# Windowed attention: band mask merged into one strip and applied on VectorE inside the row-maximum pass; score and exponential steps issued per tile instead of per head

A Trainium2 kernel in raw Bass, reviewed for correctness before it was run.

## The reference

~~~python
import numpy as np
import jax
import jax.numpy as jnp
def _softmax(x, axis=-1):
    return jax.nn.softmax(x, axis=axis)
def _gelu(x):
    return jax.nn.gelu(x, approximate=True)
def _silu(x):
    return jax.nn.silu(x)
def _sigmoid(x):
    return jax.nn.sigmoid(x)
def _layernorm(x, axis=-1, eps=1e-05):
    m = jnp.mean(x, axis=axis, keepdims=True)
    v = jnp.var(x, axis=axis, keepdims=True)
    return (x - m) / jnp.sqrt(v + eps)
def _scatter_add(tgt, idx, src, axis=0):
    return tgt.at[idx].add(src)
def _segment_sum(src, seg, n):
    return jax.ops.segment_sum(src, seg, n)
kernel_name = 'mk_seq_preln_d2_jaxref_r4_888953'
def setup_inputs(seed: int=0):
    np.random.seed(seed)
    _w = jnp.asarray
    def _L0_attn_setup():
        import jax, jax.numpy as jnp
        import numpy as np
        import math
        B, N, E, D = (4, 2048, 256, 64)
        key = jax.random.key(seed)
        kx, kq, kk, kv, ko = jax.random.split(key, 5)
        x = jax.random.normal(kx, (B, N, E), dtype=jnp.float32)
        wq = jnp.sign(jax.random.normal(kq, (D, E), dtype=jnp.float32)) / math.sqrt(E)
        wk = jnp.sign(jax.random.normal(kk, (D, E), dtype=jnp.float32)) / math.sqrt(E)
        wv = jnp.sign(jax.random.normal(kv, (D, E), dtype=jnp.float32)) / math.sqrt(E)
        wo = jnp.sign(jax.random.normal(ko, (E, D), dtype=jnp.float32)) / math.sqrt(D)
        return {'x': x, 'wq': wq, 'wk': wk, 'wv': wv, 'wo': wo}
    _L0_attn_in = _L0_attn_setup()
    def _L0_ffn_setup():
        import jax, jax.numpy as jnp
        import numpy as np
        HIDDEN = 256
        N_EXPERTS = 8
        TOP_K = 2
        INTER = 352
        N_SHARED = 2
        SCALE = 1.0
        key = jax.random.key(seed)
        ks = jax.random.split(key, 9)
        s_h = 1.0 / np.sqrt(HIDDEN)
        s_i = 1.0 / np.sqrt(INTER)
        x = jax.random.normal(ks[0], (2, 512, HIDDEN), dtype=jnp.float32)
        gate_w = jax.random.uniform(ks[1], (N_EXPERTS, HIDDEN), jnp.float32, -s_h, s_h)
        wg = jax.random.uniform(ks[2], (N_EXPERTS, HIDDEN, INTER), jnp.float32, -s_h, s_h)
        wu = jax.random.uniform(ks[3], (N_EXPERTS, HIDDEN, INTER), jnp.float32, -s_h, s_h)
        wd = jax.random.uniform(ks[4], (N_EXPERTS, INTER, HIDDEN), jnp.float32, -s_i, s_i)
        si = INTER * N_SHARED
        s_si = 1.0 / np.sqrt(si)
        swg = jax.random.uniform(ks[5], (HIDDEN, si), jnp.float32, -s_h, s_h)
        swu = jax.random.uniform(ks[6], (HIDDEN, si), jnp.float32, -s_h, s_h)
        swd = jax.random.uniform(ks[7], (si, HIDDEN), jnp.float32, -s_si, s_si)
        return {'x': x, 'gate_w': gate_w, 'wg': wg, 'wu': wu, 'wd': wd, 'swg': swg, 'swu': swu, 'swd': swd}
    _L0_ffn_in = _L0_ffn_setup()
    def _L1_attn_setup():
        import jax, jax.numpy as jnp
        import numpy as np
        EMB = 256
        HEADS = 16
        WINDOW = 128
        key = jax.random.key(seed)
        ks = jax.random.split(key, 9)
        B, N = (2, 512)
        s = 0.02
        f32 = jnp.float32
        return {'x': jax.random.normal(ks[0], (B, N, EMB), dtype=f32), 'Wq': jax.random.normal(ks[1], (EMB, EMB), dtype=f32) * s, 'bq': jnp.zeros((EMB,), dtype=f32), 'Wk': jax.random.normal(ks[2], (EMB, EMB), dtype=f32) * s, 'bk': jnp.zeros((EMB,), dtype=f32), 'Wv': jax.random.normal(ks[3], (EMB, EMB), dtype=f32) * s, 'bv': jnp.zeros((EMB,), dtype=f32), 'Wp': jax.random.normal(ks[4], (EMB, EMB), dtype=f32) * s, 'bp': jnp.zeros((EMB,), dtype=f32)}
    _L1_attn_in = _L1_attn_setup()
    def _L1_ffn_setup():
        import jax, jax.numpy as jnp
        import numpy as np
        D = 256
        H = 1024
        E = 8
        B, N = (2, 512)
        key = jax.random.key(seed)
        ks = jax.random.split(key, 5)
        x = jax.random.normal(ks[0], (B, N, D), dtype=jnp.float32)
        W1 = jax.random.normal(ks[1], (E, D, H), dtype=jnp.float32) / np.sqrt(D)
        W2 = jax.random.normal(ks[2], (E, H, D), dtype=jnp.float32) / np.sqrt(H)
        Wg = jax.random.normal(ks[3], (D, E), dtype=jnp.float32) / np.sqrt(D)
        bg = jax.random.normal(ks[4], (E,), dtype=jnp.float32) * 0.01
        return {'x': x, 'W1': W1, 'W2': W2, 'Wg': Wg, 'bg': bg}
    _L1_ffn_in = _L1_ffn_setup()
    _d = {'L0_attn_x': _L0_attn_in['x'], 'L0_attn_wq': _L0_attn_in['wq'], 'L0_attn_wk': _L0_attn_in['wk'], 'L0_attn_wv': _L0_attn_in['wv'], 'L0_attn_wo': _L0_attn_in['wo'], 'L0_ffn_gate_w': _L0_ffn_in['gate_w'], 'L0_ffn_wg': _L0_ffn_in['wg'], 'L0_ffn_wu': _L0_ffn_in['wu'], 'L0_ffn_wd': _L0_ffn_in['wd'], 'L0_ffn_swg': _L0_ffn_in['swg'], 'L0_ffn_swu': _L0_ffn_in['swu'], 'L0_ffn_swd': _L0_ffn_in['swd'], 'L1_attn_Wq': _L1_attn_in['Wq'], 'L1_attn_bq': _L1_attn_in['bq'], 'L1_attn_Wk': _L1_attn_in['Wk'], 'L1_attn_bk': _L1_attn_in['bk'], 'L1_attn_Wv': _L1_attn_in['Wv'], 'L1_attn_bv': _L1_attn_in['bv'], 'L1_attn_Wp': _L1_attn_in['Wp'], 'L1_attn_bp': _L1_attn_in['bp'], 'L1_ffn_W1': _L1_ffn_in['W1'], 'L1_ffn_W2': _L1_ffn_in['W2'], 'L1_ffn_Wg': _L1_ffn_in['Wg'], 'L1_ffn_bg': _L1_ffn_in['bg']}
    _x0 = _d['L0_attn_x']
    _d['L0_attn_x'] = jax.random.normal(jax.random.fold_in(jax.random.key(seed), 1), (8, 512, 256), dtype=_x0.dtype)
    del _x0
    return _d
def reference(L0_attn_x, L0_attn_wq, L0_attn_wk, L0_attn_wv, L0_attn_wo, L0_ffn_gate_w, L0_ffn_wg, L0_ffn_wu, L0_ffn_wd, L0_ffn_swg, L0_ffn_swu, L0_ffn_swd, L1_attn_Wq, L1_attn_bq, L1_attn_Wk, L1_attn_bk, L1_attn_Wv, L1_attn_bv, L1_attn_Wp, L1_attn_bp, L1_ffn_W1, L1_ffn_W2, L1_ffn_Wg, L1_ffn_bg):
    def _L0_attn_ref(x, wq, wk, wv, wo):
        import jax, jax.numpy as jnp
        import numpy as np
        import math
        B, N, E, D = (4, 2048, 256, 64)
        Q = jnp.einsum('bne,de->bnd', x, wq)
        K = jnp.einsum('bne,de->bnd', x, wk)
        V = jnp.einsum('bne,de->bnd', x, wv)
        energy = jnp.einsum('bnd,bne->bde', K, V)
        context = jnp.einsum('bnd,bde->bne', Q, energy)
        context = context * jnp.asarray(math.sqrt(3.0 / D), dtype=context.dtype)
        out = jnp.einsum('bnd,ed->bne', context, wo)
        return out
    def _L0_ffn_ref(x, gate_w, wg, wu, wd, swg, swu, swd):
        import jax, jax.numpy as jnp
        import numpy as np
        HIDDEN = 256
        N_EXPERTS = 8
        TOP_K = 2
        INTER = 352
        N_SHARED = 2
        SCALE = 1.0
        B, S, H = x.shape
        xf = x.reshape(-1, H)
        T = xf.shape[0]
        logits = xf.astype(jnp.float32) @ gate_w.astype(jnp.float32).T
        scores = jax.nn.softmax(logits, axis=-1)
        topw, topi = jax.lax.top_k(scores, TOP_K)
        denom = topw.sum(axis=-1, keepdims=True) + 1e-20
        topw = topw / denom * SCALE
        wdense = jnp.zeros((T, N_EXPERTS), jnp.float32).at[jnp.arange(T)[:, None], topi].set(topw)
        hg = jnp.einsum('th,ehi->eti', xf, wg)
        hu = jnp.einsum('th,ehi->eti', xf, wu)
        eo = jnp.einsum('eti,eih->eth', jax.nn.silu(hg) * hu, wd)
        y = jnp.einsum('te,eth->th', wdense, eo)
        shared = jax.nn.silu(xf @ swg) * (xf @ swu) @ swd
        return (y + shared).reshape(B, S, H)
    def _L1_attn_ref(x, Wq, bq, Wk, bk, Wv, bv, Wp, bp):
        import jax, jax.numpy as jnp
        import numpy as np
        EMB = 256
        HEADS = 16
        WINDOW = 128
        B, N, E = x.shape
        H = HEADS
        d = E // H
        def proj(W, b):
            y = jnp.einsum('bne,fe->bnf', x, W) + b
            return y.reshape(B, N, H, d).transpose(0, 2, 1, 3)
        q = proj(Wq, bq)
        k = proj(Wk, bk)
        v = proj(Wv, bv)
        energy = jnp.einsum('bhqd,bhkd->bhqk', q, k)
        idx = jnp.arange(N)
        out_of_window = jnp.abs(idx[:, None] - idx[None, :]) > WINDOW
        fmin = jnp.finfo(jnp.float32).min
        energy = jnp.where(out_of_window, fmin, energy)
        scaling = jnp.sqrt(jnp.float32(E))
        att = jax.nn.softmax(energy / scaling, axis=-1)
        out = jnp.einsum('bhqk,bhkd->bhqd', att, v)
        out = out.transpose(0, 2, 1, 3).reshape(B, N, E)
        return jnp.einsum('bne,fe->bnf', out, Wp) + bp
    def _L1_ffn_ref(x, W1, W2, Wg, bg):
        import jax, jax.numpy as jnp
        import numpy as np
        D = 256
        H = 1024
        E = 8
        B, N = (2, 512)
        b, n, d = x.shape
        e = Wg.shape[1]
        xf = x.reshape(b * n, d)
        logits = xf @ Wg + bg
        one_hot = jax.nn.one_hot(jnp.argmax(logits, axis=-1), e, dtype=x.dtype)
        h = jax.nn.gelu(jnp.einsum('td,edh->eth', xf, W1), approximate=True)
        y = jnp.einsum('eth,ehd->etd', h, W2)
        out = jnp.einsum('etd,te->td', y, one_hot)
        return out.reshape(b, n, d)
    x = L0_attn_x
    x = x + _L0_attn_ref(_layernorm(x, axis=-1), L0_attn_wq, L0_attn_wk, L0_attn_wv, L0_attn_wo)
    x = x + _L0_ffn_ref(_layernorm(x, axis=-1), L0_ffn_gate_w, L0_ffn_wg, L0_ffn_wu, L0_ffn_wd, L0_ffn_swg, L0_ffn_swu, L0_ffn_swd)
    x = x + _L1_attn_ref(_layernorm(x, axis=-1), L1_attn_Wq, L1_attn_bq, L1_attn_Wk, L1_attn_bk, L1_attn_Wv, L1_attn_bv, L1_attn_Wp, L1_attn_bp)
    x = x + _L1_ffn_ref(_layernorm(x, axis=-1), L1_ffn_W1, L1_ffn_W2, L1_ffn_Wg, L1_ffn_bg)
    return x
_drawn_inputs = setup_inputs
def setup_inputs(seed=0):
    import zlib
    import numpy as np
    out = dict(_drawn_inputs(seed))
    spreads = {'L1_attn_bq': (0.0, 2.0),
     'L1_attn_bk': (0.0, 2.0),
     'L1_attn_bv': (0.0, 0.8),
     'L1_attn_bp': (0.0, 2.0)}
    factors = {'L0_ffn_gate_w': 8.0,
     'L0_ffn_wg': 8.0,
     'L0_ffn_wu': 8.0,
     'L0_ffn_wd': 8.0,
     'L0_ffn_swg': 8.0,
     'L0_ffn_swu': 8.0,
     'L0_ffn_swd': 8.0,
     'L1_attn_Wq': 8.0,
     'L1_attn_Wk': 8.0,
     'L1_attn_Wv': 8.0,
     'L1_attn_Wp': 8.0,
     'L1_ffn_W1': 6.672,
     'L1_ffn_W2': 5.999,
     'L1_ffn_Wg': 6.311,
     'L1_ffn_bg': 8.0}
    for name, (base, spread) in spreads.items():
        noise = np.random.default_rng([zlib.crc32(name.encode()), seed]).standard_normal(out[name].shape)
        drawn = base * np.exp(spread * noise) if base else spread * noise
        out[name] = jnp.asarray(drawn.astype(out[name].dtype))
    for name, factor in factors.items():
        out[name] = (out[name] * factor).astype(out[name].dtype)
    return out
~~~

## The kernel before

This version passed the check below.

Parts that the change does not touch are left out, as marked.

~~~python
from contextlib import ExitStack
import concourse.bass as bass
from concourse import mybir
F32 = mybir.dt.float32
F32R = mybir.dt.float32r
BF16 = mybir.dt.bfloat16
I32 = mybir.dt.int32
ALU = mybir.AluOpType
ACT = mybir.ActivationFunctionType
AX = mybir.AxisListType
P = 128
B, N, E = 8, 512, 256
TPB = N // P
NT = B * TPB
EC = E // P
D0 = 64
NX = 8
TOP0, TOP1 = 2, 1
INTER = 352
SI = 704
HID = 1024
NBLK0 = NT * TOP0 + NX - 1
NBLK1 = NT * TOP1 + NX - 1
H, DH = 16, 16
G = 4
SLOT = 64
EPS = 1e-5
MASKED = -3.0e38
class Lane:
# ... lines 30 to 42 left out
    def dma(self, channel, emit):
        channel[1] += 16
        self.todo.append(lambda e: emit(e).then_inc(channel[0], 16))
        return (channel[0], channel[1])
class Ring:
    def __init__(self, slots, readers=None):
        self.slots, self.readers, self.at = slots, {} if readers is None else readers, 0
        self.taken = set()
    def take(self, lane):
        slot = self.slots[self.at % len(self.slots)]
        self.at += 1
        assert slot not in self.taken, slot
        self.taken.add(slot)
        for part in slot if isinstance(slot, tuple) else (slot,):
            lane.wait(*self.readers.get(part, ()))
# ... lines 58 to 64 left out
        for k in reversed(range(len(steps))):
            if 0 <= t - k < n:
                steps[k](t - k)
def build(nc, a, out):
    ctx = ExitStack()
    with ctx:
        def sb(name, shape, dt=F32):
            return ctx.enter_context(nc.sbuf_tensor(name, shape, dt))
        def sem(name):
            return ctx.enter_context(nc.semaphore(name))
        def channel(name):
            return [sem(name), 0]
        X = sb("X", [P, NT, E])
        ARENA = 32768
        arena_at = nc.sbuf_base
        arena = sb("arena", [P, ARENA])
        def over(name, word, shape, dt):
            return nc.alloc_sbuf_tensor_at(name, shape, dt, offset=arena_at + 4 * word)
        q_rows = over("q_rows", 0, [P, 2, TPB, H * SLOT], F32R)
        k_rows = over("k_rows", 8192, [P, TPB, H * SLOT], F32R)
        qT = over("qT", 12288, [P, H // 2, N], F32R)
        kT = over("kT", 16384, [P, H // 2, N], F32R)
        work = sb("work", [P, 8192])
        ident = sb("ident", [P, P])
        ident_b = sb("ident_b", [P, P], BF16)
        before = sb("before", [P, P])
        ones = sb("ones", [P, P])
        mask_lo = sb("mask_lo", [P, P], BF16)
        mask_hi = sb("mask_hi", [P, P], BF16)
        logits = sb("logits", [P, NT, NX])
        w_gate = sb("w_gate", [P, 2, EC, NX])
        b_gate = sb("b_gate", [P, NX])
        b_qkv = sb("b_qkv", [P, 3 * E])
        b_p = sb("b_p", [P, E])
        stats = sb("stats", [P, 2 * TPB, 6])
        mv = sb("mv", [P, NT, 2])
        veps = sb("veps", [P, NT])
        rstd = sb("rstd", [P, NT])
        minus_half = sb("minus_half", [P, NT])
        restart = sb("restart", [P, NX, NT])
        descending = sb("descending", [P, NX])
        c_got = sb("c_got", [P, 2, E])
        blk_first = sb("blk_first", [P, NT])
        count = sb("count", [P, P])
        blk_no = count[:, 0:NBLK0]
        blk_expert = sb("blk_expert", [P, 2, NBLK0], I32)
        top_w = sb("top_w", [P, TOP0, NT])
        slot_of = sb("slot_of", [P, 3, NT], I32)
        iota_i = sb("iota_i", [P, P], I32)
        row_no = sb("row_no", [P, 1])
        token_of = sb("token_of", [P, 2, NBLK0], I32)
        token_out = sb("token_out", [P, NBLK1], I32)
        small = sb("small", [P, 12, NT])
        normed = [nc.dram_tensor(f"normed{l}", [NT * P, E], F32, kind="Internal").ap() for l in range(2)]
        resid = nc.dram_tensor("resid", [NT * P, E], F32, kind="Internal").ap()
        results = nc.dram_tensor("results", [NBLK0 * P, E], F32, kind="Internal").ap()
        psum = ctx.enter_context(nc.psum_tensor("psum", [P, 8, 512], F32))
        bank_readers = {}
        def banks(slots):
            return Ring(slots, bank_readers)
        block = ctx.enter_context(nc.Block())
        pe, act, dve, pool, sp = (Lane(sem(f"s_{n}")) for n in ("pe", "act", "dve", "pool", "sp"))
# ... lines 127 to 148 left out
        DC = 3
        IC = [P, P, INTER - 2 * P]
        wd0 = carve(arena, 11264, NX, DC, E)
        sgu = carve(arena, 17408, EC, 2, SI)
        SC = [P] * 5 + [SI - 5 * P]
        sdn = carve(arena, 20224, len(SC), E)
        xnT_all = carve(arena, 21760, B, EC, N)
        w_qkv = carve(arena, 30720, EC, 3 * E)
        w_p = carve(arena, 30720 - 0 + 1536, EC, E)
        w12 = carve(arena, 0, NX, EC * HID + HID * E // P)
        w1 = w12[:, :, 0:EC * HID].rearrange("p x (c n) -> p x c n", c=EC)
        w2 = w12[:, :, EC * HID:].rearrange("p x (c n) -> p x c n", n=E)
        w_kv = carve(arena, 29952, EC, 2 * D0)
        w_q = carve(arena, 30208, EC, D0)
        w_o = arena[0:D0, 30336:30336 + E]
        xn = carve(work, 0, 2, TPB, E)
        xnT = carve(work, 2048, 2, EC, N)
        pool.do(lambda e: e.memset(minus_half[:, :], -0.5))
        made = pool.mark(lambda e: e.memset(ident[:, :], 0.0))
        pool.wait(made)
        k_ident = pool.mark(lambda e: e.affine_select(
            out=ident[:, :], in_=ident[:, :], compare_op=ALU.not_equal, fill=1.0, base=0,
            pattern=[[-1, P]], channel_multiplier=1))
        pool.do(lambda e: e.memset(ones[:, :], 1.0))
        pool.do(lambda e: e.memset(mask_lo[:, :], 0.0))
        pool.do(lambda e: e.memset(mask_hi[:, :], 0.0))
        made = pool.mark(lambda e: e.memset(before[:, :], 1.0))
        pool.wait(made)
        pool.do(lambda e: e.affine_select(out=before[:, :], in_=before[:, :], compare_op=ALU.is_gt, fill=0.0,
                                          base=0, pattern=[[1, P]], channel_multiplier=-1))
        pool.do(lambda e: e.affine_select(out=mask_lo[:, :], in_=mask_lo[:, :], compare_op=ALU.is_ge,
                                          fill=MASKED, base=0, pattern=[[1, P]], channel_multiplier=-1))
        pool.do(lambda e: e.affine_select(out=mask_hi[:, :], in_=mask_hi[:, :], compare_op=ALU.is_ge,
                                          fill=MASKED, base=0, pattern=[[-1, P]], channel_multiplier=1))
        k_iota = pool.mark(lambda e: e.iota(iota_i[:, :], [[1, P]], base=0, channel_multiplier=0))
        dve.wait(k_iota)
        dve.do(lambda e: e.tensor_copy(ident_b[:, :], ident[:, :]))
        dve.do(lambda e: e.tensor_copy(count[:, :], iota_i[:, :]))
        made = pool.mark(lambda e: e.iota(token_of[:, 0, 0:1], [[1, 1]], base=0, channel_multiplier=1))
        dve.wait(made)
        dve.do(lambda e: e.tensor_copy(row_no[:, :], token_of[:, 0, 0:1]))
        made = dve.mark(lambda e: e.memset(restart[:, :, :], 1.0))
        dve.wait(made)
        dve.do(lambda e: e.memset(restart[:, :, 0:1], 0.0))
        dve.do(lambda e: e.tensor_scalar(blk_first[:, :], blk_no[:, 0:NT], float(P), None, ALU.mult))
        k_const = dve.mark(lambda e: e.tensor_scalar(descending[:, :], blk_no[:, 0:NX], -1.0, float(NX),
                                                     ALU.mult, ALU.add))
        x_in = a["x"].rearrange("b (t p) c -> p b t c", p=P)
        k_x = []
        for b in range(B):
            k_x.append(sp.dma(c_x[b], lambda e, b=b: e.dma_start(X[:, b * TPB:(b + 1) * TPB, :], x_in[:, b, :, :])))
        act.dma(c_wa, lambda e: e.dma_start(w_kv, a["wkvT"].rearrange("(c p) n -> p c n", p=P)))
        act.dma(c_wa, lambda e: e.dma_start(w_q, a["wqT"].rearrange("(c p) n -> p c n", p=P)))
        act.dma(c_wa, lambda e: e.dma_start(w_o, a["woT"]))
        for l, n in enumerate(("gate0T", "gate1")):
            k_wa = act.dma(c_wa, lambda e, l=l, n=n: e.dma_start(
                w_gate[:, l, :, :], a[n].rearrange("(c p) n -> p c n", p=P)))
        act.dma(c_bias, lambda e: e.dma_start(b_qkv[:, :], a["bqkv"].rearrange("(o n) -> o n", o=1).broadcast_to([P, 3 * E])))
        act.dma(c_bias, lambda e: e.dma_start(b_p[:, :], a["bp"].rearrange("(o n) -> o n", o=1).broadcast_to([P, E])))
        k_bias = act.dma(c_bias, lambda e: e.dma_start(b_gate[:, :], a["bg"].rearrange("(o n) -> o n", o=1).broadcast_to([P, NX])))
        for i, n in enumerate(("swg", "swu")):
# ... lines 210 to 221 left out
        def norm_stats(b):
# ... lines 223 to 230 left out
            s = slice(b * TPB, (b + 1) * TPB)
            m = dve.mark(lambda e: e.tensor_scalar(veps[:, s], mv[:, s, 1], EPS, None, ALU.add))
            pool.wait(m)
            k_rstd[b] = pool.mark(lambda e: e.tensor_tensor(rstd[:, s], veps[:, s], minus_half[:, s], ALU.pow))
        def norm_apply(t, dst):
            dve.wait(k_rstd[t // TPB])
            return dve.mark(lambda e: e.tensor_scalar(dst, X[:, t, :], mv[:, t, 0:1], rstd[:, t:t + 1],
                                                      ALU.subtract, ALU.mult))
        xn_ring = Ring([0, 1])
        a_banks = tr_banks = banks([6, 7])
        xnT_ring = Ring([0, 1])
        def norm_batch(b, ring):
            s = ring.take(dve)
# ... lines 244 to 250 left out
        def transpose_batch(s, k_xn, dst, ring_of_banks, ring, *others):
            pe.wait(k_ident, k_xn)
            marks = []
            for c in range(EC):
                bk = ring_of_banks.take(pe)
                for t in range(TPB):
                    emit = lambda e, bk=bk, t=t, c=c: e.transpose(
                        psum[:, bk, t * P:(t + 1) * P], xn[:, s, t, c * P:(c + 1) * P], ident[:, :])
                    m = pe.mark(emit) if t == TPB - 1 else pe.do(emit)
                lane = (act, dve)[c]
# ... lines 261 to 273 left out
        st = [dict() for _ in range(B)]
        scale = (3.0 / D0) ** 0.5
        kv_readers, en_readers, ew_readers = (Ring([0, 1]) for _ in range(3))
        qT_readers = Ring([0, 1, 2, 3])
        def a_norm(b):
            st[b]["xn"] = norm_batch(b, xn_ring)
# ... lines 280 to 284 left out
        def a_qkv(b):
# ... lines 286 to 308 left out
            a_banks.give(bq, k)
            st[b]["qT"] = qs, k
        def a_energy(b):
            s, k = st[b]["kv"]
# ... lines 313 to 324 left out
        def a_fold(b):
            s, k = st[b]["en"]
            pe.wait(k)
            bk = a_banks.take(pe)
            m = pe.mark(lambda e: e.matmul(psum[0:D0, bk, 0:E], en_sb[0:D0, s, :], w_o, start=True, stop=True))
            en_readers.give(s, m)
            q = ew_readers.take(act)
            act.wait(m)
            k = act.mark(lambda e: e.activation(ew_sb[0:D0, q, :], psum[0:D0, bk, 0:E], ACT.Copy, scale=scale))
            a_banks.give(bk, k)
            st[b]["ew"] = q, k
        def a_out(b):
            s, k = st[b]["ew"]
            qs, kq = st[b]["qT"]
            pe.wait(k, kq)
            for h in range(TPB // 2):
                bk = a_banks.take(pe)
                for u in range(2):
                    t = 2 * h + u
                    emit = lambda e, t=t, u=u, bk=bk: e.matmul(
                        psum[:, bk, u * E:(u + 1) * E], qT_sb[0:D0, qs, t * P:(t + 1) * P], ew_sb[0:D0, s, :],
                        start=True, stop=True)
                    m = pe.mark(emit) if u else pe.do(emit)
                t0 = b * TPB + 2 * h
                dve.wait(m)
                k = dve.mark(lambda e, t0=t0, bk=bk: e.tensor_tensor(
                    X[:, t0:t0 + 2, :], X[:, t0:t0 + 2, :],
                    psum[:, bk, :].rearrange("p (t c) -> p t c", t=2), ALU.add))
                a_banks.give(bk, k)
                k_resid[t0] = k_resid[t0 + 1] = k
# ... lines 355 to 380 left out
        def route(l, k_logits, ring, at):
# ... lines 382 to 392 left out
            if l == 0:
                step(lambda e: e.tensor_reduce(sm(0), logits[:, :, :], AX.X, ALU.max))
                yield
                k = step(lambda e: e.tensor_tensor(v["lg"], logits[:, :, :], wide(sm(0)), ALU.subtract))
                yield
                act.wait(k)
                k = act.mark(lambda e: e.activation(v["sc"], v["lg"], ACT.Exp))
                dve.wait(k)
                step(lambda e: e.tensor_reduce(sm(1), v["sc"], AX.X, ALU.add))
                yield
                step(lambda e: e.reciprocal(sm(2), sm(1)))
# ... lines 404 to 406 left out
            else:
                step(lambda e: e.tensor_tensor(v["sc"], logits[:, :, :], each(b_gate[:, :]), ALU.add))
                yield
            for j in range(top):
# ... lines 411 to 500 left out
        def invert(l, ring, at, kept):
            top, nblk = (TOP0, TOP1)[l], (NBLK0, NBLK1)[l]
            CH = 4
# ... lines 504 to 552 left out
            dve.wait(k)
            k = dve.mark(lambda e: e.scalar_tensor_tensor(f[1], tile_no, float(P), f[0], ALU.mult, ALU.add))
            dve.wait(k)
            k_token = dve.mark(lambda e: e.tensor_copy(token_of[:, l, 0:nblk], f[1]))
            if l == 1:
                k = dve.mark(lambda e: e.scalar_tensor_tensor(f[2], taken, -float(2 * NT * P), f[1], ALU.mult, ALU.add))
                dve.wait(k)
                k = dve.mark(lambda e: e.tensor_scalar(f[2], f[2], float(2 * NT * P), None, ALU.add))
                dve.wait(k)
                k_token = dve.mark(lambda e: e.tensor_copy(token_out[:, :], f[2]))
# ... lines 563 to 567 left out
        aT_s = carve(work, 6656, 3, N)
        sil_ring, aT_ring = Ring([0, 1]), Ring([0, 1, 2])
        NC = len(SC)
        sh = {}
# ... lines 572 to 592 left out
        def s_down(b, c):
# ... lines 594 to 599 left out
            for t in range(TPB):
                emit = lambda e, t=t: e.matmul(
                    psum[:, ys[t // 2], (t % 2) * E:(t % 2 + 1) * E], aT_s[0:w, q, t * P:(t + 1) * P], sdn[0:w, c, :],
                    start=(c == 0 and t % 2 == 0), stop=(c == NC - 1 and t % 2 == 1), skip_group_check=True)
                m = pe.mark(emit) if t == TPB - 1 else pe.do(emit)
            aT_ring.give(q, m)
            if c == NC - 1:
                dve.wait(m)
                t0 = b * TPB
                k = dve.mark(lambda e: e.tensor_tensor(
                    X[:, t0:t0 + TPB, :].rearrange("p t c -> p (t c)"), X[:, t0:t0 + TPB, :].rearrange("p t c -> p (t c)"),
                    psum[:, 0:2, :].rearrange("p a n -> p (a n)"), ALU.add))
                y_banks.give(ys, k)
                for t in range(TPB):
# ... lines 614 to 634 left out
        A_STEPS = [norm_stats, a_norm, a_turn, a_qkv, a_energy, a_fold, a_out, norm_stats, m_norm, m_turn, m_gate]
        PACE, LEAD = 3, 11
# ... lines 637 to 656 left out
        def turn_rows(s, k, xs, xsT, bring, tring, ring):
            pe.wait(k)
            bk = bring.take(pe)
            for c in range(EC):
                emit = lambda e, c=c: e.transpose(psum[:, bk, c * P:(c + 1) * P], xs[:, s, c * P:(c + 1) * P], ident[:, :])
                m = pe.mark(emit) if c else pe.do(emit)
            ring.give(s, m)
# ... lines 664 to 677 left out
        def experts0():
# ... lines 679 to 682 left out
            aT = carve(work, 6848, 2, DC * P)
            rx, rt, ry, rh, ra = Ring([0, 1, 2]), Ring([0, 1]), Ring([0, 1, 2]), Ring([0, 1]), Ring([0, 1])
            t_banks, u_banks, o_banks = banks([4, 5]), banks([(0, 1), (2, 3)]), banks([6, 7])
            it = [dict() for _ in range(NBLK0)]
# ... lines 687 to 717 left out
            def turn_h(b):
# ... lines 719 to 721 left out
                for c in range(DC):
                    emit = lambda e, c=c: e.transpose(psum[0:IC[c], bk, c * P:(c + 1) * P],
                                                      hsil[:, s, c * P:c * P + IC[c]], ident[:, :])
                    m = pe.mark(emit) if c == DC - 1 else pe.do(emit)
                rh.give(s, m)
# ... lines 727 to 747 left out
            return list(k_done.values()), it[NBLK0 - 1]["done"]
        k_res0, k_experts0 = experts0()
        def fetch(t, j):
            s = got_ring.take(pool)
            pool.wait(*k_res0)
            k = pool.dma(c_gath[s], lambda e: e.indirect_dma_start(
                out=c_got[:, s, :], out_offset=None, in_=results,
                in_offset=bass.IndirectOffsetOnAxis(ap=slot_of[:, j, t:t + 1], axis=0)))
            got[t, j] = s, k
        def add_fetched(t, j):
            s, k = got[t, j]
            dve.wait(k, k_resid[t])
            k = dve.mark(lambda e: e.scalar_tensor_tensor(
                X[:, t, :], c_got[:, s, :], top_w[:, j, t:t + 1], X[:, t, :], ALU.mult, ALU.add))
            got_ring.give(s, k)
            k_resid[t] = k
        got, got_ring = {}, Ring([0, 1])
        ROWS_S, ROWS_T = 3 * DH, 3 * DH + 2
        NG = H // G
        q_rowsv = q_rows[:, :, :, :].rearrange("p s t (h f) -> p s t h f", f=SLOT)
        k_rowsv = k_rows[:, :, :].rearrange("p t (h f) -> p t h f", f=SLOT)
        v32 = carve(arena, 20480, 2, TPB, H, 2 * DH)
        pT = carve(arena, 24576, 4, G, 3 * P)
        qk = carve(work, 4096, 2, 2 * E)
        oT = carve(work, 5632, N)
        o = carve(work, 6144, TPB, E)
        oT2 = carve(work, 7168, EC, N)
        mx = small[:, 0:4, :].rearrange("p a b -> p (a b)").rearrange("p (s t h) -> p s t h", s=2, t=TPB)
        rec = small[:, 4, 0:TPB * G].rearrange("p (t g) -> p t g", t=TPB)
        s_banks = banks([0, 1, 2, 3, 4, 5, 6])
        O_BANK = banks([7])
        qkv_ring, pT_ring = Ring([0, 1]), Ring([0, 1, 2, 3])
        q_ring, k_ring, v_ring = Ring([0, 1]), Ring([0]), Ring([0, 1])
        o_ring, oT_ring, oT2_ring, rec_ring = (Ring([0]) for _ in range(4))
        ct = [dict() for _ in range(B)]
        un = [dict() for _ in range(B * NG)]
        def window(i):
            return max(i - 1, 0) * P, min(i + 2, TPB) * P
        pool.wait(k_experts0)
        act.wait(k_experts0)
        dve.wait(k_experts0)
        pool.do(lambda e: e.memset(v32, 0.0))
        pool.do(lambda e: e.memset(q_rows[:, :, :, :].bitcast(F32), 0.0))
        k_pads = pool.mark(lambda e: e.memset(k_rows[:, :, :].bitcast(F32), 0.0))
        pool.wait(k_pads)
        pool.do(lambda e: e.memset(v32[:, :, :, :, DH:DH + 1], 1.0))
        k_pads = pool.mark(lambda e: e.memset(k_rowsv[:, :, :, ROWS_S:ROWS_T].bitcast(F32), 1.0))
        act.wait(k_pads)
        dve.wait(k_pads)
        def c_norm(b):
            ct[b]["xn"] = norm_batch(b, xn_ring)
        def c_turn(b):
# ... lines 800 to 802 left out
            kb = pool.mark(lambda e: e.tensor_tensor(
                X[:, t0:t0 + TPB, :], X[:, t0:t0 + TPB, :],
                b_p[:, :].rearrange("p (o c) -> p o c", o=1).broadcast_to([P, TPB, E]), ALU.add))
            for t in range(TPB):
                k_resid[t0 + t] = kb
            xs = xnT_ring.take(act)
            dve.wait(*xnT_ring.readers.get(xs, ()))
            ct[b]["xnT"] = xs, transpose_batch(s, k, xnT[:, xs, :, :], s_banks, xn_ring)
        def c_qkv(b, t):
            xs, ks = ct[b]["xnT"]
# ... lines 813 to 816 left out
            qs, vs = ct[b]["q"], ct[b]["v"]
            bqk, bv = s_banks.take(pe), s_banks.take(pe)
            for bk, n0, n1 in ((bqk, 0, 2 * E), (bv, 2 * E, 3 * E)):
                for c in range(EC):
# ... lines 821 to 829 left out
            dve.wait(mqk, k_bias)
            k = dve.mark(lambda e: e.tensor_tensor(qk[:, s, :], psum[:, bqk, :], b_qkv[:, 0:2 * E], ALU.add))
            s_banks.give(bqk, k)
            dve.wait(m)
            heads = lambda v: v.rearrange("p (h d) -> p h d", d=DH)
            kv_done = dve.mark(lambda e: e.tensor_tensor(
                v32[:, vs, t, :, 0:DH], heads(psum[:, bv, 0:E]), heads(b_qkv[:, 2 * E:3 * E]), ALU.add))
            s_banks.give(bv, kv_done)
            q_in, k_in = heads(qk[:, s, 0:E]), heads(qk[:, s, E:2 * E])
            parts = lambda v: v[:, :, 0:3 * DH].rearrange("p h (s d) -> p h s d", d=DH)
# ... lines 840 to 850 left out
        def rows_to_cols(src, g, dst, lane):
            for i in range(2):
                p = 2 * g + i
                bk = s_banks.take(pe)
                for t in range(TPB):
                    emit = lambda e, p=p, t=t, bk=bk: e.transpose(
                        psum[:, bk, t * P:(t + 1) * P], src(t, p).bitcast(F32), ident[:, :])
                    m = pe.mark(emit) if t == TPB - 1 else pe.do(emit)
                lane.wait(m)
                if lane is act:
                    k = act.mark(lambda e, p=p, bk=bk: e.activation(dst[:, p, :], psum[:, bk, :], ACT.Copy))
                else:
                    k = dve.mark(lambda e, p=p, bk=bk: e.tensor_copy(dst[:, p, :], psum[:, bk, :]))
                s_banks.give(bk, k)
            return m, k
        def u_cols(u):
            b, g = divmod(u, NG)
            qs = ct[b]["q"]
            pe.wait(*ct[b]["rows"])
            for lane in (act, dve):
                lane.wait(*cols_readers.get(g, ()))
            m, kk = rows_to_cols(lambda t, p: k_rows[:, t, p * P:(p + 1) * P], g, kT, act)
            if g == NG - 1:
                k_ring.give(ct[b]["k"], m)
            _, kq = rows_to_cols(lambda t, p: q_rows[:, qs, t, p * P:(p + 1) * P], g, qT, dve)
            un[u]["cols"] = kk, kq
        cols_readers = {}
        def u_scores(u, i, hd):
            b, g = divmod(u, NG)
            lo, hi = window(i)
            w = hi - lo
            pe.wait(*un[u]["cols"])
            p, r = 2 * g + hd // 2, SLOT * (hd % 2)
            bk = s_banks.take(pe)
            pe.do(lambda e: e.matmul(
                psum[:, bk, 0:w], qT[r:r + ROWS_S, p, i * P:(i + 1) * P], kT[r:r + ROWS_S, p, lo:hi],
                start=True, stop=False))
            if i > 0:
                m = pe.mark(lambda e: e.matmul(
                    psum[:, bk, 0:P], ident_b[:, :], mask_lo[:, :], start=False, stop=(i == TPB - 1)))
            if i < TPB - 1:
                m = pe.mark(lambda e: e.matmul(
                    psum[:, bk, w - P:w], ident_b[:, :], mask_hi[:, :], start=False, stop=True))
            dve.wait(m)
            k = dve.mark(lambda e: e.tensor_reduce(
                mx[:, b % 2, i, G * g + hd:G * g + hd + 1], psum[:, bk, 0:w], AX.X, ALU.max))
            s_banks.give(bk, k)
            un[u]["mx"] = k
        def u_maxima(u):
            b, g = divmod(u, NG)
            qs = ct[b]["q"]
            m_in = mx[:, b % 2, :, G * g:G * g + G]
            rows_of = q_rowsv[:, qs, :, G * g:G * g + G, :]
            dve.wait(un[u]["mx"])
            k = dve.mark(lambda e: e.tensor_scalar(rows_of[:, :, :, ROWS_S], m_in, -1.0, None, ALU.mult))
            dve.wait(k)
            k = dve.mark(lambda e: e.scalar_tensor_tensor(
                rows_of[:, :, :, ROWS_S + 1], m_in, -1.0, rows_of[:, :, :, ROWS_S].bitcast(F32), ALU.mult, ALU.subtract))
            un[u]["maxima"] = k
        def u_cols_again(u):
            b, g = divmod(u, NG)
            qs = ct[b]["q"]
            pe.wait(un[u]["maxima"])
            m, k = rows_to_cols(lambda t, p: q_rows[:, qs, t, p * P:(p + 1) * P], g, qT, act)
            if g == NG - 1:
                q_ring.give(qs, m)
            un[u]["cols2"] = k
        def u_exp(u, j, hd):
            b, g = divmod(u, NG)
            lo, hi = window(j)
            w = hi - lo
            if hd == 0:
                un[u]["pT", j] = pT_ring.take(act)
            s = un[u]["pT", j]
            pe.wait(un[u]["cols2"])
            p, r = 2 * g + hd // 2, SLOT * (hd % 2)
            bk = s_banks.take(pe)
            m = pe.mark(lambda e: e.matmul(
                psum[:, bk, 0:w], kT[r:r + ROWS_T, p, j * P:(j + 1) * P], qT[r:r + ROWS_T, p, lo:hi],
                start=True, stop=True))
            act.wait(m)
            k = act.mark(lambda e: e.activation(
                pT[:, s, hd, 0:w], psum[:, bk, 0:w], ACT.Exp, scale=1.0 / E ** 0.5))
            s_banks.give(bk, k)
            if hd < G - 1:
                return
            if j == TPB - 1:
                cols_readers[g] = (m,)
            pool.wait(k)
            if j > 0:
                k = pool.mark(lambda e: e.affine_select(
                    out=pT[:, s, :, 0:P], in_=pT[:, s, :, 0:P], compare_op=ALU.is_ge, fill=0.0, base=0,
                    pattern=[[0, G], [1, P]], channel_multiplier=-1))
            if j < TPB - 1:
                k = pool.mark(lambda e: e.affine_select(
                    out=pT[:, s, :, w - P:w], in_=pT[:, s, :, w - P:w], compare_op=ALU.is_ge, fill=0.0, base=0,
                    pattern=[[0, G], [-1, P]], channel_multiplier=1))
            un[u]["pT", j] = s, k
        def u_values(u, j):
            b, g = divmod(u, NG)
            lo, hi = window(j)
            s, k = un[u]["pT", j]
            vs = ct[b]["v"]
            if j == 0:
                un[u]["o"] = O_BANK.take(pe)
            bk = un[u]["o"]
            pe.wait(k, ct[b]["k_v"])
            for hh in range(G):
                emit = lambda e, hh=hh: e.matmul(
                    psum[32 * hh:32 * hh + 32, bk, lo:hi], v32[:, vs, j, G * g + hh, :], pT[:, s, hh, 0:hi - lo],
                    start=(j == 0), stop=(j == TPB - 1), skip_group_check=True)
                m = pe.mark(emit) if hh == G - 1 else pe.do(emit)
            pT_ring.give(s, m)
            if j == TPB - 1:
                if g == NG - 1:
# ... lines 966 to 969 left out
                O_BANK.give(bk, k)
                un[u]["oT"] = k
        def u_out(u):
            b, g = divmod(u, NG)
            pe.wait(un[u]["oT"])
            bk = s_banks.take(pe)
            for t in range(TPB):
                emit = lambda e, t=t: e.transpose(psum[:, bk, t * P:(t + 1) * P], oT[:, t * P:(t + 1) * P], ident[:, :])
                m = pe.mark(emit) if t == TPB - 1 else pe.do(emit)
            oT_ring.give(0, m)
# ... lines 980 to 986 left out
            k = dve.mark(lambda e: e.tensor_tensor(
                o[:, :, G * DH * g:G * DH * (g + 1)].rearrange("p t (h d) -> p t h d", h=G), v[:, :, :, 0:DH],
                rec.rearrange("p t (h i) -> p t h i", i=1).broadcast_to([P, TPB, G, DH]), ALU.mult))
            s_banks.give(bk, k)
            rec_ring.give(0, k)
            ct[b]["o"] = k
        def c_project(b):
# ... lines 994 to 996 left out
            for c in range(EC):
                bk = s_banks.take(pe)
                for t in range(TPB):
                    emit = lambda e, t=t, c=c, bk=bk: e.transpose(
                        psum[:, bk, t * P:(t + 1) * P], o[:, t, c * P:(c + 1) * P], ident[:, :])
                    m = pe.mark(emit) if t == TPB - 1 else pe.do(emit)
                act.wait(m)
                k = act.mark(lambda e, c=c, bk=bk: e.activation(oT2[:, c, :], psum[:, bk, :], ACT.Copy))
                s_banks.give(bk, k)
            o_ring.give(0, m)
            ct[b]["oT2"] = k
        def c_residual(b):
            pe.wait(ct[b]["oT2"])
            for half in range(TPB // 2):
                bk = s_banks.take(pe)
                for t in (2 * half, 2 * half + 1):
                    for c in range(EC):
# ... lines 1014 to 1019 left out
                k = dve.mark(lambda e, t0=t0, bk=bk: e.tensor_tensor(
                    X[:, t0:t0 + 2, :].rearrange("p t c -> p (t c)"), X[:, t0:t0 + 2, :].rearrange("p t c -> p (t c)"),
                    psum[:, bk, :], ALU.add))
                s_banks.give(bk, k)
                k_resid[t0] = k_resid[t0 + 1] = k
            oT2_ring.give(0, m)
# ... lines 1026 to 1032 left out
        def d_turn(b):
            s, k, ct[b]["kept"] = ct[b]["xn4"]
            xs = xnT_ring.take(act)
            dve.wait(*xnT_ring.readers.get(xs, ()))
            ct[b]["xnT4"] = xs, transpose_batch(s, k, xnT[:, xs, :, :], s_banks, xn_ring, ct[b]["kept"])
        def d_gate(b):
            xs, ks = ct[b]["xnT4"]
            m, ct[b]["gate"] = gate(1, b, xnT[:, xs, :, :], ks, s_banks)
            xnT_ring.give(xs, m)
        k_w = {}
# ... lines 1043 to 1048 left out
                return q_ring.readers[x]
            if x == 2:
                return k_ring.readers[0]
            if x in (3, 4):
                return cols_readers[NG - 1]
            return v_ring.readers[0] + v_ring.readers[1] + (ct[B - 1]["projected"] if x == NX - 1 else ())
        NU = B * NG
        cc = {}
        PRE = 4 * NG
        for b in range(B):
            s0 = (b - 1) * PRE
            for i in range(TPB * TOP0):
                t, j = b * TPB + i // TOP0, i % TOP0
                at(cc, s0 - 1 + i, 9, fetch, t, j)
                at(cc, s0 + i, 8, add_fetched, t, j)
            at(cc, s0 + 8, 9, norm_stats, b)
            at(cc, s0 + 9, 7, c_norm, b)
            at(cc, s0 + 10, 9, c_turn, b)
            for t in range(TPB):
                at(cc, s0 + 11 + t, 9, c_qkv, b, t)
        for u in range(NU):
            b, g = divmod(u, NG)
            at(cc, 4 * u - 1, 8, u_cols, u)
            for i in range(TPB):
                for hd in range(G):
                    at(cc, 4 * u + i, hd, u_scores, u, i, hd)
                    at(cc, 4 * (u + 1) + i + 1, hd + 0.5, u_exp, u, i, hd)
                at(cc, 4 * (u + 1) + i + 3, 3.7, u_values, u, i)
            at(cc, 4 * (u + 1), -1, u_maxima, u)
            at(cc, 4 * (u + 1), 6, u_cols_again, u)
            at(cc, 4 * (u + 1) + 7, 4, u_out, u)
            if g == NG - 1:
                s1 = 4 * (u + 1) + 8
                at(cc, s1, 5, c_project, b)
                at(cc, s1 + 1, 5, c_residual, b)
                at(cc, s1 + 2, 9, norm_stats, b)
                at(cc, s1 + 3, 7, d_norm, b)
                at(cc, s1 + 4, 9, d_turn, b)
                at(cc, s1 + 5, 9, d_gate, b)
        end = 4 * NU
        at(cc, end - 3, 10, load_expert, 2)
        at(cc, end - 12, 10, load_expert, (B - 2) % 2)
        at(cc, end + 1, 10, load_expert, (B - 1) % 2)
        for x in (3, 4):
            at(cc, end + 5, 10, load_expert, x)
        for x in (5, 6, 7):
            at(cc, end + 10, 10, load_expert, x)
        run(cc)
        for _ in find_rows(1, ct[B - 1]["gate"], s_banks, 4096, 0, [ct[b]["kept"] for b in (B - 2, B - 1)]):
            pass
        k_expert1, k_token1 = found["expert", 1], found["token", 1]
        def experts1():
# ... lines 1101 to 1105 left out
            y = carve(work, 6400, 3, E)
            rx, rt, rh, ra, rr, ry = (Ring(list(range(n))) for n in (3, 2, 2, 2, 4, 3))
            x_banks, u_banks, t_banks, o_banks = banks([6]), banks([(0, 1), (2, 3)]), banks([(4, 5)]), banks([7])
            it = [dict() for _ in range(NBLK1)]
            k_done = {}
            kept = [k_token1, k_expert1, ct[B - 1]["stored"]] + [ct[b]["kept"] for b in (B - 2, B - 1)]
            HC = HID // P
# ... lines 1113 to 1141 left out
            def turn_h(b):
# ... lines 1143 to 1145 left out
                for c in range(HC):
                    emit = lambda e, c=c: e.transpose(psum[:, pair[c // 4], (c % 4) * P:(c % 4 + 1) * P],
                                                      h[:, s, c * P:(c + 1) * P], ident[:, :])
                    m = pe.mark(emit) if c % 4 == 3 else pe.do(emit)
                    if c == 3:
# ... lines 1151 to 1159 left out
            def down(b):
# ... lines 1161 to 1173 left out
                dve.wait(m, k)
                k = dve.mark(lambda e: e.tensor_tensor(y[:, s, :], psum[:, bk, 0:E], xr[:, r, :], ALU.add))
                o_banks.give(bk, k)
                rr.give(r, k)
                pool.wait(k)
                k_done[s] = pool.dma(c_out[s], lambda e: e.indirect_dma_start(
                    out=out.rearrange("b n c -> (b n) c"),
                    out_offset=bass.IndirectOffsetOnAxis(ap=token_out[:, b:b + 1], axis=0),
                    in_=y[:, s, :], in_offset=None, bounds_check=NT * P - 1, oob_is_err=False))
                ry.give(s, k_done[s])
            pipeline(NBLK1, [load, lambda b: None, lambda b: (turn(b), load_residual(b)), up, turn_h, down])
# ... lines 1185 to 1206 left out
def kernel(**inputs):
# ... lines 1208 to 1224 left out
    arrays = {f"in_{k}": np.ascontiguousarray(v) for k, v in arrays.items()}
    nc = bacc.Bacc("TRN2", target_bir_lowering=False, num_devices=1)
    aps = {k[3:]: nc.dram_tensor(k, v.shape, mybir.dt.from_np(v.dtype), kind="ExternalInput").ap()
           for k, v in arrays.items()}
    out = nc.dram_tensor("out", arrays["in_x"].shape, F32, kind="ExternalOutput").ap()
# ... lines 1230 to 1232 left out
~~~

## The change

The score pass of the layer-1 attention used up to two extra bf16 matmuls per head to add the band mask into PSUM before a VectorE maximum. This version keeps one `[P, 3 * P]` strip (lower triangle, zeros, upper triangle) and lets a single `tensor_tensor_reduce` add the strip slice to the PSUM scores and reduce to the row maximum. The masked sums go to a two-slot bf16 scratch that nothing reads. `u_scores` and `u_exp` now loop over the four heads themselves, which simplifies the schedule.

~~~diff
--- before.py
+++ after.py
@@ -85,13 +85,11 @@
         qT = over("qT", 12288, [P, H // 2, N], F32R)
         kT = over("kT", 16384, [P, H // 2, N], F32R)
         work = sb("work", [P, 8192])
         ident = sb("ident", [P, P])
-        ident_b = sb("ident_b", [P, P], BF16)
         before = sb("before", [P, P])
         ones = sb("ones", [P, P])
-        mask_lo = sb("mask_lo", [P, P], BF16)
-        mask_hi = sb("mask_hi", [P, P], BF16)
+        mask = sb("mask", [P, 3 * P], BF16)
         logits = sb("logits", [P, NT, NX])
         w_gate = sb("w_gate", [P, 2, EC, NX])
         b_gate = sb("b_gate", [P, NX])
         b_qkv = sb("b_qkv", [P, 3 * E])
@@ -169,21 +167,19 @@
         k_ident = pool.mark(lambda e: e.affine_select(
             out=ident[:, :], in_=ident[:, :], compare_op=ALU.not_equal, fill=1.0, base=0,
             pattern=[[-1, P]], channel_multiplier=1))
         pool.do(lambda e: e.memset(ones[:, :], 1.0))
-        pool.do(lambda e: e.memset(mask_lo[:, :], 0.0))
-        pool.do(lambda e: e.memset(mask_hi[:, :], 0.0))
+        pool.do(lambda e: e.memset(mask[:, :], 0.0))
         made = pool.mark(lambda e: e.memset(before[:, :], 1.0))
         pool.wait(made)
         pool.do(lambda e: e.affine_select(out=before[:, :], in_=before[:, :], compare_op=ALU.is_gt, fill=0.0,
                                           base=0, pattern=[[1, P]], channel_multiplier=-1))
-        pool.do(lambda e: e.affine_select(out=mask_lo[:, :], in_=mask_lo[:, :], compare_op=ALU.is_ge,
+        pool.do(lambda e: e.affine_select(out=mask[:, 0:P], in_=mask[:, 0:P], compare_op=ALU.is_ge,
                                           fill=MASKED, base=0, pattern=[[1, P]], channel_multiplier=-1))
-        pool.do(lambda e: e.affine_select(out=mask_hi[:, :], in_=mask_hi[:, :], compare_op=ALU.is_ge,
+        pool.do(lambda e: e.affine_select(out=mask[:, 2 * P:], in_=mask[:, 2 * P:], compare_op=ALU.is_ge,
                                           fill=MASKED, base=0, pattern=[[-1, P]], channel_multiplier=1))
         k_iota = pool.mark(lambda e: e.iota(iota_i[:, :], [[1, P]], base=0, channel_multiplier=0))
         dve.wait(k_iota)
-        dve.do(lambda e: e.tensor_copy(ident_b[:, :], ident[:, :]))
         dve.do(lambda e: e.tensor_copy(count[:, :], iota_i[:, :]))
         made = pool.mark(lambda e: e.iota(token_of[:, 0, 0:1], [[1, 1]], base=0, channel_multiplier=1))
         dve.wait(made)
         dve.do(lambda e: e.tensor_copy(row_no[:, :], token_of[:, 0, 0:1]))
@@ -768,8 +764,10 @@
         k_rowsv = k_rows[:, :, :].rearrange("p t (h f) -> p t h f", f=SLOT)
         v32 = carve(arena, 20480, 2, TPB, H, 2 * DH)
         pT = carve(arena, 24576, 4, G, 3 * P)
         qk = carve(work, 4096, 2, 2 * E)
+        masked = carve(work, 5120, 2 * 3 * P // 2).bitcast(BF16).rearrange("p (s n) -> p s n", s=2)
+        masked_ring = Ring([0, 1])
         oT = carve(work, 5632, N)
         o = carve(work, 6144, TPB, E)
         oT2 = carve(work, 7168, EC, N)
         mx = small[:, 0:4, :].rearrange("p a b -> p (a b)").rearrange("p (s t h) -> p s t h", s=2, t=TPB)
@@ -874,28 +872,26 @@
                 k_ring.give(ct[b]["k"], m)
             _, kq = rows_to_cols(lambda t, p: q_rows[:, qs, t, p * P:(p + 1) * P], g, qT, dve)
             un[u]["cols"] = kk, kq
         cols_readers = {}
-        def u_scores(u, i, hd):
+        def u_scores(u, i):
             b, g = divmod(u, NG)
             lo, hi = window(i)
-            w = hi - lo
+            w, off = hi - lo, i * P - lo
             pe.wait(*un[u]["cols"])
-            p, r = 2 * g + hd // 2, SLOT * (hd % 2)
-            bk = s_banks.take(pe)
-            pe.do(lambda e: e.matmul(
-                psum[:, bk, 0:w], qT[r:r + ROWS_S, p, i * P:(i + 1) * P], kT[r:r + ROWS_S, p, lo:hi],
-                start=True, stop=False))
-            if i > 0:
-                m = pe.mark(lambda e: e.matmul(
-                    psum[:, bk, 0:P], ident_b[:, :], mask_lo[:, :], start=False, stop=(i == TPB - 1)))
-            if i < TPB - 1:
-                m = pe.mark(lambda e: e.matmul(
-                    psum[:, bk, w - P:w], ident_b[:, :], mask_hi[:, :], start=False, stop=True))
-            dve.wait(m)
-            k = dve.mark(lambda e: e.tensor_reduce(
-                mx[:, b % 2, i, G * g + hd:G * g + hd + 1], psum[:, bk, 0:w], AX.X, ALU.max))
-            s_banks.give(bk, k)
+            for hd in range(G):
+                p, r = 2 * g + hd // 2, SLOT * (hd % 2)
+                bk = s_banks.take(pe)
+                m = pe.mark(lambda e, r=r, p=p, bk=bk: e.matmul(
+                    psum[:, bk, 0:w], qT[r:r + ROWS_S, p, i * P:(i + 1) * P], kT[r:r + ROWS_S, p, lo:hi],
+                    start=True, stop=True))
+                js = masked_ring.take(dve)
+                dve.wait(m)
+                k = dve.mark(lambda e, hd=hd, bk=bk, js=js: e.tensor_tensor_reduce(
+                    masked[:, js, 0:w], psum[:, bk, 0:w], mask[:, P - off:P - off + w], 1.0, MASKED,
+                    ALU.add, ALU.max, mx[:, b % 2, i, G * g + hd:G * g + hd + 1]))
+                masked_ring.give(js, k)
+                s_banks.give(bk, k)
             un[u]["mx"] = k
         def u_maxima(u):
             b, g = divmod(u, NG)
             qs = ct[b]["q"]
@@ -914,27 +910,24 @@
             m, k = rows_to_cols(lambda t, p: q_rows[:, qs, t, p * P:(p + 1) * P], g, qT, act)
             if g == NG - 1:
                 q_ring.give(qs, m)
             un[u]["cols2"] = k
-        def u_exp(u, j, hd):
+        def u_exp(u, j):
             b, g = divmod(u, NG)
             lo, hi = window(j)
             w = hi - lo
-            if hd == 0:
-                un[u]["pT", j] = pT_ring.take(act)
-            s = un[u]["pT", j]
+            s = pT_ring.take(act)
             pe.wait(un[u]["cols2"])
-            p, r = 2 * g + hd // 2, SLOT * (hd % 2)
-            bk = s_banks.take(pe)
-            m = pe.mark(lambda e: e.matmul(
-                psum[:, bk, 0:w], kT[r:r + ROWS_T, p, j * P:(j + 1) * P], qT[r:r + ROWS_T, p, lo:hi],
-                start=True, stop=True))
-            act.wait(m)
-            k = act.mark(lambda e: e.activation(
-                pT[:, s, hd, 0:w], psum[:, bk, 0:w], ACT.Exp, scale=1.0 / E ** 0.5))
-            s_banks.give(bk, k)
-            if hd < G - 1:
-                return
+            for hd in range(G):
+                p, r = 2 * g + hd // 2, SLOT * (hd % 2)
+                bk = s_banks.take(pe)
+                m = pe.mark(lambda e, r=r, p=p, bk=bk: e.matmul(
+                    psum[:, bk, 0:w], kT[r:r + ROWS_T, p, j * P:(j + 1) * P], qT[r:r + ROWS_T, p, lo:hi],
+                    start=True, stop=True))
+                act.wait(m)
+                k = act.mark(lambda e, hd=hd, bk=bk: e.activation(
+                    pT[:, s, hd, 0:w], psum[:, bk, 0:w], ACT.Exp, scale=1.0 / E ** 0.5))
+                s_banks.give(bk, k)
             if j == TPB - 1:
                 cols_readers[g] = (m,)
             pool.wait(k)
             if j > 0:
@@ -1069,12 +1062,11 @@
         for u in range(NU):
             b, g = divmod(u, NG)
             at(cc, 4 * u - 1, 8, u_cols, u)
             for i in range(TPB):
-                for hd in range(G):
-                    at(cc, 4 * u + i, hd, u_scores, u, i, hd)
-                    at(cc, 4 * (u + 1) + i + 1, hd + 0.5, u_exp, u, i, hd)
-                at(cc, 4 * (u + 1) + i + 3, 3.7, u_values, u, i)
+                at(cc, 4 * u + i, 0, u_scores, u, i)
+                at(cc, 4 * (u + 1) + i + 1, 2, u_exp, u, i)
+                at(cc, 4 * (u + 1) + i + 3, 3, u_values, u, i)
             at(cc, 4 * (u + 1), -1, u_maxima, u)
             at(cc, 4 * (u + 1), 6, u_cols_again, u)
             at(cc, 4 * (u + 1) + 7, 4, u_out, u)
             if g == NG - 1:
~~~

## The check

The check is the build for the chip, then a run in the instruction-level simulator with its race detector on. The run must end, and the outputs must be finite and agree with the reference within bounds. The ways it can end:

A. it passes
B. a data race: two accesses to the same memory (SBUF, PSUM or DRAM) that nothing orders, a PSUM bank conflict among them
C. a semaphore race: a wait that different increments can meet, or an increment or clear that is not ordered with a wait and can change what the wait sees
D. deadlock or hang: instructions wait on each other for ever, whether the build finds the cycle, the simulator stops, or the run times out
E. NaN or inf turns up in an output or on the way
F. wrong values: finite, but they differ from the reference by more than the check allows
G. a read of memory that was never written or still holds another tile's data, or an access out of bounds
H. the build refuses the kernel: no space, an operand or instruction that the hardware rules do not allow, or a check of the builder such as low-precision accumulation
I. the chip stops the program with an error

## The review, before the run

**Mask geometry.** `off = i*P - lo` is 0 for i=0 and 128 otherwise, and the slice is `mask[:, P - off:P - off + w]`.
- i=0: w=256, columns 128..384, zeros then upper triangle.
- i=1,2: w=384, the whole strip.
- i=3: w=256, columns 0..256, lower triangle then zeros.

These match the masks the removed matmuls added. The `affine_select` patterns are unchanged.

**Mask initialisation.** Pool memsets the whole strip, and the wait on `made` (a later Pool instruction) precedes both selects, as before. The selects write disjoint columns. They precede `k_iota` on Pool, and `dve.wait(k_iota)` runs long before any score. DVE is now the reader, so the order is direct. No middle column is left unwritten.

**Scratch.** `masked` takes 384 words at 5120, so 5120..5504. `qk` ends at 4096+1024=5120 and `oT` starts at 5632; `xn` and `xnT` end at 4096. It overlaps no visible phase-C buffer. 384 words give 768 bf16, two slots of 384, and the largest w is 384.

Earlier tenants of `work` are closed by `dve.wait(k_experts0)`. Output DMAs of earlier expert blocks are closed through `fetch`, which waits `k_res0`, and `add_fetched`, which DVE waits on before batch 0 is normalised. Later tenants (`find_rows` at 4096, `experts1`) start after the last gate or `k_token1`, which follow the last score on DVE.

**Scratch reuse.** Only DVE writes it. `masked_ring.take(dve)` waits on the mark from two uses earlier, already issued on the same lane, so it cannot block for ever.

**PSUM banks.** Each head takes a bank on PE, and DVE or ACT gives it back in the same iteration, so the `taken` assertion holds. A tick takes eight score and exponential banks from seven, and PE waits only for already issued readers. The single matmul with `start=True, stop=True` leaves no group open.

**Closures.** Emission is deferred. Loop variables `r`, `p`, `bk`, `hd` and `js` are bound as defaults; `w`, `lo`, `hi`, `i`, `s`, `b`, `g` are fixed per call.

**mx.** Four DVE writes per tile. `un[u]["mx"]` keeps the last mark of i=3. `u_maxima` at tick 4(u+1), order -1, waits on it. Earlier writes are in order on DVE.

**Schedule.** `u_exp` (2) precedes `u_values` (3), which precedes `u_out` (4), the same relative order as before. `pT_ring`: exp at T, values at T+2, so three of four slots are taken at most. `u_cols_again` overwrites `qT` only after PE transposes issued behind the score matmuls. `cols_readers[g]` still gets the last exponential matmul, and `load_expert` at end+5 follows it at end+4.

**Numerics.** -3.0e38 fits bf16, and adding scores of a few hundred stays finite. The bf16 output is discarded. Even if the maximum came from rounded values, it is only a softmax shift, stored in `q_rows` and used in numerator and denominator alike. With scores of a few hundred, a 0.4% error changes the exponent by about 0.1 after the 1/16 scale. The initial value MASKED cannot exceed a real maximum, since the diagonal is always in the window.

**Operand rules.** One tensor input is in PSUM and one in SBUF; the Trainium skill's page on PSUM allows VectorE at most one tensor input from PSUM. The write goes to SBUF, so PSUM's 4-byte write rule is not involved. `accum_out` is fp32 `[P, 1]`.

**Least trust.** The `tensor_tensor_reduce` call itself: its positional order (scale, initial value, two ops, accumulator), mixed fp32 and bf16 inputs, and a bf16 main output could meet a builder check. Beside it is the size-changing `.bitcast(BF16)`; visible uses elsewhere only swap F32 and F32R. If that did not double the last dimension, `masked[:, js, 0:w]` would overrun 192 columns. The code is written as if both are known to work, and nothing shown contradicts it. A leftover use of `ident_b` in the omitted lines is unlikely.

A 0.76, B 0.05, C 0.01, D 0.02, E 0.02, F 0.03, G 0.02, H 0.08, I 0.01

Forecast: A.

## The result

The version passed the check.

## Why

The version built, ran to its end with the race detector on, and agreed with the reference. No run with a part of the change left out is shown, so the explanation below comes from the code.

**Deferred emission.** Lanes queue lambdas; `Lane.dma` shows `self.todo.append(lambda e: ...)`. The old `u_scores` and `u_exp` handled one head per call, so their lambdas could read `p`, `r` and `bk` freely. The new ones loop over four heads, and each loop variable is bound: `lambda e, r=r, p=p, bk=bk`, `lambda e, hd=hd, bk=bk, js=js` and `lambda e, hd=hd, bk=bk`. Without `bk=bk`, all four matmuls of a tile would go to the last head's bank.

**PSUM banks.** In each trip PE takes a bank, `dve.wait(m)` or `act.wait(m)` orders the reader behind the matmul, and `s_banks.give(bk, k)` holds the next taker behind the reader. In the changed functions, every wait names a mark made by a call that the schedule emits earlier, so those waits cannot form a cycle. The lone matmul carries `start=True, stop=True`, so no accumulation group spans instructions.

**Scratch.** `qk` covers words 4096 to 5120 of `work`, `masked` covers 5120 to 5504, and `oT` starts at 5632. The 384 words give two bf16 rows of 384, which is the largest `w`. Only VectorE writes them, and `masked_ring.take(dve)` waits for the write two uses back. Had the carve lacked `.bitcast(BF16)`, a row would hold 192 columns and the 384-wide write would not fit.

**Earlier tenants of that scratch.** VectorE waits for `k_experts0`. Pool waits for `k_res0` before each fetch, and `add_fetched` waits for the fetch. The expert buffers are partly in omitted lines, so there the detector's silence is the evidence.

**Row maxima.** Each tile writes four columns of `mx`. `un[u]["mx"]` ends as the last mark of tile 3, and `u_maxima` waits for it before reading. In `u_exp`, the final `k` and `m` likewise stand for all four heads, because the marks on one lane rise in order.

**The p ring.** The exponential step of tile `j` runs at tick 4(u+1)+j+1, order 2; the value step runs two ticks later, order 3. At most three of four slots are held. A delay of four ticks would hold five and trip `assert slot not in self.taken, slot`.

**Mask slice.** The slice is columns 128 to 384 for i=0, 0 to 384 for i=1 and 2, and 0 to 256 for i=3. Each holds the triangles that the removed matmuls added. MASKED is -3.0e38, which bf16 can hold, and adding a score leaves it finite. A fill of -3.4e38, rounded to nearest, would become minus infinity in bf16.

**What the evidence does not settle.** The maximum is only a shift: the exponentials feed both the values and the ones column of `v32`, so the shift cancels. The weights that count in the output are masked by the two unchanged `affine_select` calls on `pT`.

From the input factors, q and k have a standard deviation near 3.25. That puts the standard deviation of the scores near 42, or 2.6 after the 1/16 scale (an estimate, not run). A strip shifted by a tile would probably still have passed. The strip's correctness therefore rests on the arithmetic above, and the pass says little about whether the reduction sees the fp32 or the bf16 sum.

The pass does settle that the build accepts `tensor_tensor_reduce` with these arguments and dtypes, and that it yields a usable shift.

## On a chip

The simulator pass does not show how the chip runs `tensor_tensor_reduce` with an fp32 PSUM input, a bf16 SBUF input and a bf16 output; nothing shown covers it. The Trainium skill's page on VectorE says an op that also writes out its accumulator is two instructions, so a chip run should confirm that the mark on this call covers the accumulator write that `u_maxima` waits for. Whether the change saves time is also not run.

## The review in hindsight

The forecast was right. The steps that decided it were the word ranges of `masked`, the bound loop variables, the bank pairing per trip and the ring count of three out of four. It named `tensor_tensor_reduce` and the size-changing `.bitcast(BF16)` as the places of least trust, and the build and run answered both.

Two places are thin. "With scores of a few hundred" was taken without deriving it; the input factors give a standard deviation near 42, which makes that figure a far tail and strengthens the argument.

The review also said the maximum is "only a softmax shift" but used that only against rounding. The same fact means that the output is nearly blind to an error in the strip, since Pool's unchanged selects on `pT` do the masking that counts. So the slice arithmetic was right, but a slip there might not have made this check fail.

## What to carry to other kernels

When a function that handled one item per call is turned into a loop over items, and instructions are emitted later, check that every loop variable used in a lambda is bound as a default. When a throwaway output needs scratch, add up the word ranges of its neighbours and find what closes the earlier tenants. Ask also whether the final output depends on the value that was changed: a softmax shift cancels as long as the exponentials neither overflow nor vanish, so a pass says little about the mask behind it.
